# A change to a kernel

A Trainium2 kernel in Tile. Each change is traced through the code before it is run; then its result is given, and at the end why.

## The inputs

From the reference program:

~~~python
kernel_name = 'mk_adaln_attn_ffn_d1_seqx_r8_38d985'
~~~

The reference program's inputs, by name, type and shape:

~~~text
x: float32 [128, 32, 512]
itok_B_0_15: int32 [128]
itok_B_3_7: int32 [128]
L0_cond_weights: float32 [16, 32, 32]
L0_attn_w_qkv: float32 [1536, 512]
L0_attn_q_ln_w: float32 [512]
L0_attn_q_ln_b: float32 [512]
L0_attn_k_ln_w: float32 [512]
L0_attn_k_ln_b: float32 [512]
L0_attn_w_out: float32 [512, 512]
L0_cond2_weight: float32 [8, 512, 512]
L0_ffn_gate_w: float32 [512, 8]
L0_ffn_up_w: float32 [512, 1024]
L0_ffn_down_w: float32 [1024, 512]
L0_ffn_fc1_w: float32 [512, 256]
L0_ffn_fc2_w: float32 [256, 512]
L0_ffn_expert_w: float32 [256, 256]
L0_ffn_ln_gamma: float32 [512]
L0_ffn_ln_beta: float32 [512]
~~~

## The kernel

This version passes the check below.

~~~python
from contextlib import ExitStack
import numpy as np
import concourse.bass as bass
import concourse.tile as tile
from concourse import mybir
from concourse.bass import ds, ts
from concourse.masks import make_identity
from concourse._compat import with_exitstack
F32 = mybir.dt.float32
I32 = mybir.dt.int32
AF = mybir.ActivationFunctionType
ALU = mybir.AluOpType
AX = mybir.AxisListType
P = 128
B, S, D = 128, 32, 512
H, HD = 32, 16
NT = B * S
NTILE = NT // P
SEQ = P // S
DC = D // P
HC = H // DC
HQ = HC // 2
INT = 1024
FC = INT // P
LAT = 256
LC = LAT // P
NE = 8
NA = 8
NCOND = 16
GRP = 2
ROUT = (0, NE + D // 2, NE + D)
CLIP = 8.0
EPS = 1e-5
NEG = -1.0e30
@with_exitstack
def adaln_attn_ffn(
    ctx: ExitStack,
    tc: tile.TileContext,
    x: bass.AP,
    cond: bass.AP,
    adapter: bass.AP,
    cond_w: bass.AP,
    w_qkvT: bass.AP,
    ln_cols: bass.AP,
    w_outT: bass.AP,
    adapt_w: bass.AP,
    gate_w: bass.AP,
    up_w: bass.AP,
    down_w: bass.AP,
    fc1T: bass.AP,
    fc2_w: bass.AP,
    expertT: bass.AP,
    gamma: bass.AP,
    beta: bass.AP,
    attn_bias: bass.AP,
    masks: bass.AP,
    out: bass.AP,
):
    nc = tc.nc
    const = ctx.enter_context(tc.tile_pool(name="const", bufs=1))
    ps = ctx.enter_context(tc.tile_pool(name="ps", bufs=8, space=bass.MemoryType.PSUM))
    def bank(name):
        return ps.tile([P, 512], F32, tag="ps", name=name)
    ident = const.tile([P, P], F32, name="ident")
    make_identity(nc, ident)
    eps = const.tile([P, 1], F32, name="eps")
    nc.gpsimd.memset(eps, EPS)
    cond_b = const.tile([P, NTILE], I32, name="cond_b")
    nc.sync.dma_start(
        out=cond_b, in_=cond.unsqueeze(1).broadcast_to([SEQ, S, NTILE])
    )
    msk = const.tile([P, SEQ + HC], F32, name="msk")
    nc.scalar.dma_start(out=msk, in_=masks)
    chan = const.tile([P, NTILE], I32, name="chan")
    for j in range(SEQ):
        nc.gpsimd.iota(
            chan[j * S : (j + 1) * S, :], pattern=[[0, NTILE]], base=0, channel_multiplier=1
        )
    rows = const.tile([P, NTILE], I32, name="rows")
    nc.vector.scalar_tensor_tensor(
        out=rows, in0=cond_b, scalar=float(S), in1=chan, op0=ALU.mult, op1=ALU.add
    )
    m_seq = msk[:, 0:SEQ]
    m_half = const.tile([P, HQ], F32, name="m_half")
    nc.vector.tensor_tensor(
        out=m_half, in0=msk[:, SEQ : SEQ + HQ], in1=msk[:, SEQ + HQ : SEQ + HC], op=ALU.add
    )
    ids = const.tile([1, B], I32, name="ids")
    wqkv_sb = const.tile([P, DC, 3 * D], F32, name="wqkv_sb")
    lnc = const.tile([P, 4, DC], F32, name="lnc")
    qaff = const.tile([P, 2, DC], F32, name="qaff")
    bias_sb = const.tile([P, H * S], F32, name="bias_sb")
    wout_sb = const.tile([P, DC, D], F32, name="wout_sb")
    rout_sb = const.tile([P, DC, ROUT[2]], F32, name="rout_sb")
    up_sb = const.tile([P, DC, INT], F32, name="up_sb")
    down_sb = const.tile([P, FC, D], F32, name="down_sb")
    gam_sb = const.tile([P, D], F32, name="gam_sb")
    bet_sb = const.tile([P, D], F32, name="bet_sb")
    xp = ctx.enter_context(tc.tile_pool(name="xp", bufs=7))
    wp = ctx.enter_context(tc.tile_pool(name="wp", bufs=8))
    w1 = ctx.enter_context(tc.tile_pool(name="w1", bufs=1))
    w2 = ctx.enter_context(tc.tile_pool(name="w2", bufs=2))
    hp = ctx.enter_context(tc.tile_pool(name="hp", bufs=FC + 2))
    sm = ctx.enter_context(tc.tile_pool(name="sm", bufs=4))
    dram = ctx.enter_context(tc.tile_pool(name="dram", bufs=2, space=bass.MemoryType.DRAM))
    tiles = {}
    pairs = {}
    exp_t = wp.tile([P, LC, LAT], F32, tag="adw", name="exp_t")
    nc.scalar.dma_start(out=exp_t, in_=expertT.rearrange("(c p) f -> p c f", p=P))
    fc2_t = wp.tile([P, LC, D], F32, tag="adw", name="fc2_t")
    nc.scalar.dma_start(out=fc2_t, in_=fc2_w.rearrange("(c p) f -> p c f", p=P))
    fc1_t = w2.tile([P, LC, D], F32, tag="hT2", name="fc1_t")
    e2 = w2.tile([P, LC, D], F32, tag="hT2", name="e2")
    def routed_inner(l):
        pe2 = bank(f"pe2_{l}")
        for m in range(LC):
            nc.tensor.matmul(
                pe2, lhsT=exp_t[:, m, ts(l, P)], rhs=fc2_t[:, m, :],
                start=(m == 0), stop=(m == LC - 1),
            )
        nc.scalar.copy(e2[:, l, :], pe2)
    def routed_outer(c):
        pro = bank(f"pro_{c}")
        for l in range(LC):
            for g in range(DC):
                nc.tensor.matmul(
                    pro[ts(g, S), :],
                    lhsT=fc1_t[:, l, g * P + c * S : g * P + (c + 1) * S], rhs=e2[:, l, :],
                    start=(l == 0), stop=(l == LC - 1),
                )
        nc.scalar.copy(rout_sb[:, c, NE:], pro)
    def rstd_of(mv, n, name):
        std = sm.tile([P, n], F32, tag=f"std{n}", name=f"std_{name}")
        nc.scalar.activation(std, mv[:, :, 1], AF.Sqrt, bias=eps)
        r = sm.tile([P, n], F32, tag=f"rstd{n}", name=f"rstd_{name}")
        nc.vector.reciprocal(r, std)
        return r
    def load(t):
        x_t = xp.tile([P, D], F32, tag="x", name=f"x_{t}")
        nc.sync.dma_start(out=x_t, in_=x[ts(t, P), :])
        cw = sm.tile([P, S], F32, tag="cw", name=f"cw_{t}")
        nc.gpsimd.indirect_dma_start(
            out=cw,
            out_offset=None,
            in_=cond_w,
            in_offset=bass.IndirectOffsetOnAxis(ap=rows[:, t : t + 1], axis=0),
        )
        tiles[t] = {"x": x_t, "cw": cw}
    last_adapter_dma = []
    def load_adapters(t, cue=None):
        loads, regs = nc.values_load_multi_w_load_instructions(
            ids[0:1, ts(t, SEQ)], engines=[mybir.EngineType.SP], min_val=0, max_val=NA - 1
        )
        for ins in loads if last_adapter_dma else ():
            tc.add_manual_dep(
                ins.ins, last_adapter_dma[-1].ins.name,
                mybir.DependencyInfo(
                    mybir.DependencyClass.NoSync, mybir.DependencyReason.DATA
                ),
                reason="registers",
            )
        halves = []
        for half in range(2):
            row = []
            for j in range(SEQ):
                w = wp.tile([P, 2, D], F32, tag="adw", name=f"adw_{t}_{half}_{j}")
                dma = nc.sync.dma_start(
                    out=w.rearrange("p c o -> p (c o)"),
                    in_=adapt_w[ds(regs[j], 1), half, :, :].rearrange("a p f -> (a p) f"),
                )
                if cue is not None:
                    tc.add_manual_dep(
                        dma.ins, cue.ins.name,
                        mybir.DependencyInfo(
                            mybir.DependencyClass.Sync, mybir.DependencyReason.DATA
                        ),
                        reason="cue",
                    )
                    cue = None
                last_adapter_dma[:] = [dma]
                row.append(w)
            halves.append(row)
        tiles[t]["adw"] = halves
    def blend(t):
        s = tiles[t]
        s["blk"] = w2.tile([P, SEQ, S], F32, tag="blk", name=f"blk_{t}")
        nc.gpsimd.tensor_tensor(
            out=s["blk"],
            in0=s["cw"].unsqueeze(1).broadcast_to([P, SEQ, S]),
            in1=m_seq.unsqueeze(2).broadcast_to([P, SEQ, S]),
            op=ALU.mult,
        )
    def mix(t):
        s = tiles[t]
        pxc = bank(f"pxc_{t}")
        for c in range(DC):
            nc.tensor.matmul(
                pxc[:, ts(c, P)], lhsT=s["x"][:, ts(c, P)],
                rhs=s["blk"].rearrange("p a b -> p (a b)"), start=True, stop=True,
            )
        s["xcT"] = w2.tile([P, DC, P], F32, tag="xcT", name=f"xcT_{t}")
        nc.scalar.copy(s["xcT"].rearrange("p c n -> p (c n)"), pxc)
    def project(t, i, chunks=range(DC)):
        s = tiles[t]
        if chunks[0] == 0:
            if i == 0:
                s["qk"] = w2.tile([P, 2, D], F32, tag="qk", name=f"qk_{t}")
                s["v"] = w2.tile([P, D], F32, tag="v", name=f"v_{t}")
                s["mv"] = sm.tile([P, 2, 2], F32, tag="mv2", name=f"mv_{t}")
            s["pp", i] = bank(f"pqkv_{t}_{i}")
        for c in chunks:
            nc.tensor.matmul(
                s["pp", i], lhsT=s["xcT"][:, c, :], rhs=wqkv_sb[:, c, ts(i, D)],
                start=(c == 0), stop=(c == DC - 1),
            )
        if chunks[-1] < DC - 1:
            return
        nc.vector.tensor_scalar(
            out=s["qk"][:, i, :] if i < 2 else s["v"], in0=s["pp", i],
            scalar1=-CLIP, scalar2=CLIP, op0=ALU.max, op1=ALU.min,
        )
        if i < 2:
            st = sm.tile([P, 6], F32, tag="st", name=f"st_{t}_{i}")
            nc.vector.bn_stats(out=st, in_=s["qk"][:, i, :])
            nc.vector.bn_aggr(out=s["mv"][:, i, :], in_=st)
    def normalise(t):
        s = tiles[t]
        r = rstd_of(s["mv"], 2, f"qk_{t}")
        for i in range(2):
            nc.vector.tensor_scalar(
                out=s["qk"][:, i, :], in0=s["qk"][:, i, :],
                scalar1=s["mv"][:, i, 0:1], scalar2=r[:, i : i + 1],
                op0=ALU.subtract, op1=ALU.mult,
            )
    last_flip = []
    def after(ins, first):
        tc.add_manual_dep(
            ins.ins, first.ins.name,
            mybir.DependencyInfo(mybir.DependencyClass.NoSync, mybir.DependencyReason.DATA),
            reason="order",
        )
    def swap(srcs, name):
        n = len(srcs)
        blocks = w1.tile([P, DC, n, DC, S], F32, tag=f"blocks{n}", name=f"blocks_{name}")
        out = w1.tile([P, SEQ, n, DC, S], F32, tag=f"T{n}", name=f"T_{name}")
        for k, src in enumerate(srcs):
            last_flip[:] = [nc.vector.transpose(
                out=blocks[:, :, k], in_=src.rearrange("p (c i d) -> p i c d", c=DC, i=DC)
            )]
        away = dram.tile([SEQ, S, DC, n * P], F32, tag=f"away{n}", name=f"away_{name}")
        nc.sync.dma_start(
            out=away.rearrange("j d i n -> (j d) (i n)"),
            in_=blocks.rearrange("p i k c n -> p (i k c n)"),
        )
        for i in range(DC):
            nc.sync.dma_start(
                out=out[ts(i, S)].rearrange("p j k c n -> p j (k c n)"),
                in_=away[:, :, i].rearrange("j d n -> d j n"),
            )
        return out
    def flat(src, name):
        pt = bank(f"pt_{name}")
        for c in range(DC):
            nc.tensor.transpose(pt[:, ts(c, P)], src[:, ts(c, P)], ident)
        return pt.rearrange("p (c j n) -> p j c n", c=DC, j=SEQ)
    def turn(t):
        s = tiles[t]
        if t < 2 * GRP:
            s["T"] = w1.tile([P, SEQ, 2, DC, S], F32, tag="T2", name=f"T_qk_{t}")
            s["raw"] = [flat(s["qk"][:, i, :], f"{t}_{i}") for i in range(2)]
        else:
            s["T"] = swap([s["qk"][:, i, :] for i in range(2)], f"qk_{t}")
            s["raw"] = [s["T"][:, :, i] for i in range(2)]
    def scale(t):
        s = tiles[t]
        q, k = s["T"][:, :, 0], s["T"][:, :, 1]
        s["kx"] = w1.tile([P, DC, SEQ, HQ, S], F32, tag="kx", name=f"kx_{t}")
        for c in range(DC):
            nc.scalar.activation(
                k[:, :, c], s["raw"][1][:, :, c], AF.Identity,
                bias=lnc[:, 3, c : c + 1], scale=lnc[:, 2, c : c + 1],
            )
            kx = nc.vector.tensor_tensor(
                out=s["kx"][:, c],
                in0=k[:, :, c].unsqueeze(2).broadcast_to([P, SEQ, HQ, S]),
                in1=m_half.unsqueeze(1).unsqueeze(3).broadcast_to([P, SEQ, HQ, S]),
                op=ALU.mult,
            )
            if c == 0 and last_flip:
                after(kx, last_flip[-1])
        for c in range(DC):
            nc.scalar.activation(
                q[:, :, c], s["raw"][0][:, :, c], AF.Identity,
                bias=qaff[:, 1, c : c + 1], scale=qaff[:, 0, c : c + 1],
            )
    def scores(t):
        s = tiles[t]
        s["s"] = w1.tile([P, H, S], F32, tag="s", name=f"s_{t}")
        banks = [bank(f"psc_{t}_{r}") for r in range(2)]
        for c in range(DC):
            for b in range(SEQ):
                for r in range(2):
                    rows_r = slice(r * P // 2, (r + 1) * P // 2)
                    nc.tensor.matmul(
                        banks[r][ts(b, S), ts(c, HQ * S)],
                        lhsT=s["T"][rows_r, b, 0, c],
                        rhs=s["kx"][rows_r, c, b].rearrange("p h k -> p (h k)"),
                        start=True, stop=True,
                    )
        for r in range(2):
            nc.vector.tensor_tensor(
                out=s["s"].rearrange("p (c r h) k -> p r c (h k)", c=DC, r=2)[:, r],
                in0=banks[r].rearrange("p (c n) -> p c n", c=DC),
                in1=bias_sb.rearrange("p (c r n) -> p r c n", c=DC, r=2)[:, r],
                op=ALU.add,
            )
    def exponent(t):
        s = tiles[t]
        mx = sm.tile([P, H], F32, tag="mx", name=f"mx_{t}")
        s["mx"] = nc.vector.tensor_reduce(out=mx, in_=s["s"], axis=AX.X, op=ALU.max)
        nc.gpsimd.tensor_tensor(
            out=s["s"], in0=s["s"], in1=mx.unsqueeze(2).broadcast_to([P, H, S]),
            op=ALU.subtract,
        )
        s_flat = s["s"].rearrange("p h k -> p (h k)")
        nc.scalar.activation(s_flat, s_flat, AF.Exp)
    def share(t):
        s = tiles[t]
        den = sm.tile([P, H], F32, tag="den", name=f"den_{t}")
        nc.vector.tensor_reduce(out=den, in_=s["s"], axis=AX.X, op=ALU.add)
        rden = sm.tile([P, H], F32, tag="rden", name=f"rden_{t}")
        nc.vector.reciprocal(rden, den)
        nc.gpsimd.tensor_tensor(
            out=s["s"], in0=s["s"], in1=rden.unsqueeze(2).broadcast_to([P, H, S]), op=ALU.mult
        )
    def flip(t):
        s = tiles[t]
        s["pT"] = w1.tile([P, H, S], F32, tag="pT", name=f"pT_{t}")
        nc.vector.transpose(
            out=s["pT"].rearrange("p h q -> p (h q)"),
            in_=s["s"].rearrange("p h k -> p (h k)"),
        )
    def spread(t):
        s = tiles[t]
        s["vx"] = []
        for half in range(2):
            vx = w2.tile([P, H // 2, SEQ, HD], F32, tag="vx", name=f"vx_{t}_{half}")
            nc.gpsimd.tensor_tensor(
                out=vx,
                in0=s["v"][:, ts(half, D // 2)].rearrange("p (h d) -> p h d", d=HD).unsqueeze(2)
                .broadcast_to([P, H // 2, SEQ, HD]),
                in1=m_seq.unsqueeze(1).unsqueeze(3).broadcast_to([P, H // 2, SEQ, HD]),
                op=ALU.mult,
            )
            s["vx"].append(vx)
    def weigh(t):
        s = tiles[t]
        po = bank(f"po_{t}")
        for h in range(H):
            nc.tensor.matmul(
                po[ts(h % 4, S), :].rearrange(
                    "p (e b i d) -> p e i b d", e=DC, b=SEQ, d=HD
                )[:, h // 8, h // 4 % 2],
                lhsT=s["pT"][:, h, :],
                rhs=s["vx"][h // (H // 2)][:, h % (H // 2)],
                start=True, stop=True,
            )
        s["aT"] = w1.tile([P, DC, SEQ, S], F32, tag="aT", name=f"aT_{t}")
        nc.vector.transpose(
            out=s["aT"].rearrange("p e b q -> p (e b q)"), in_=po
        )
    def attend(t):
        s = tiles[t]
        pw = bank(f"pw_{t}")
        for g in range(4):
            nc.tensor.matmul(
                pw, lhsT=s["aT"][:, g].rearrange("p b q -> p (b q)"), rhs=wout_sb[:, g, :],
                start=(g == 0), stop=(g == 3),
            )
        nc.vector.tensor_tensor(out=s["x"], in0=s["x"], in1=pw, op=ALU.add)
    def turn_x(t):
        s = tiles[t]
        if t < GRP:
            s["xT"] = w1.tile([P, SEQ, 1, DC, S], F32, tag="T1", name=f"T_x_{t}")[:, :, 0]
            nc.scalar.copy(s["xT"], flat(s["x"], f"{t}_x"))
        else:
            s["xT"] = swap([s["x"]], f"x_{t}")[:, :, 0]
        nc.gpsimd.tensor_tensor(out=s["x"], in0=s["x"], in1=bet_sb, op=ALU.add)
    def adapt(t):
        s = tiles[t]
        if t % GRP == 0:
            pairs[t // GRP] = {
                "hT": w2.tile([P, DC, GRP * P], F32, tag="hT2", name=f"hT2_{t}"),
                "acts": [],
            }
        pad = bank(f"pad_{t}")
        for j in range(SEQ):
            for c in range(DC):
                for g in range(DC):
                    nc.tensor.matmul(
                        pad[ts(g, S), ts(j, P)], lhsT=s["xT"][:, j, c],
                        rhs=s["adw"][c // 2][j][:, c % 2, ts(g, P)],
                        start=(c == 0), stop=(c == DC - 1),
                    )
        nc.vector.transpose(
            out=pairs[t // GRP]["hT"][:, :, ts(t % GRP, P)].rearrange(
                "p e (j n) -> p e j n", j=SEQ
            ),
            in_=pad.rearrange("p (j e d) -> p e j d", j=SEQ, d=S),
        )
    def route(t, half):
        s = tiles[t]
        hT = pairs[t // GRP]["hT"]
        n = ROUT[half + 1] - ROUT[half]
        pr = bank(f"pr_{t}_{half}")
        for c in range(DC):
            nc.tensor.matmul(
                pr[:, :n], lhsT=hT[:, c, ts(t % GRP, P)],
                rhs=rout_sb[:, c, ROUT[half] : ROUT[half + 1]],
                start=(c == 0), stop=(c == DC - 1),
            )
        if half == 0:
            top = sm.tile([P, 8], F32, tag="top", name=f"top_{t}")
            nc.vector.max(out=top, in_=pr[:, :NE])
            s["gs"] = sm.tile([P, 1], F32, tag="gs", name=f"gs_{t}")
            nc.vector.tensor_tensor(out=s["gs"], in0=top[:, 0:1], in1=top[:, 1:2], op=ALU.add)
            s["y"] = w2.tile([P, D], F32, tag="y", name=f"y_{t}")
            nc.scalar.activation(s["y"][:, : n - NE], pr[:, NE:n], AF.Copy, scale=s["gs"])
        else:
            nc.scalar.activation(s["y"][:, D - n :], pr[:, :n], AF.Copy, scale=s["gs"])
    def up(g, f):
        pair = pairs[g]
        pu = bank(f"pu_{g}_{f}")
        for c in range(DC):
            nc.tensor.matmul(
                pu[:, : GRP * P], lhsT=up_sb[:, c, ts(f, P)], rhs=pair["hT"][:, c, :],
                start=(c == 0), stop=(c == DC - 1),
            )
        a = hp.tile([P, GRP * P], F32, tag="act", name=f"act_{g}_{f}")
        nc.scalar.activation(a, pu[:, : GRP * P], AF.Relu)
        nc.gpsimd.tensor_tensor(out=a, in0=a, in1=a, op=ALU.mult)
        pair["acts"].append(a)
    def down(t, quarter):
        s = tiles[t]
        if quarter == 0:
            s["pd"] = bank(f"pd_{t}")
        for f in range(2 * quarter, 2 * quarter + 2):
            nc.tensor.matmul(
                s["pd"], lhsT=pairs[t // GRP]["acts"][f][:, ts(t % GRP, P)],
                rhs=down_sb[:, f, :], start=(f == 0), stop=(f == FC - 1),
            )
    def total(t):
        s = tiles[t]
        y = s["y"]
        nc.vector.tensor_tensor(out=y, in0=y, in1=s["pd"], op=ALU.add)
        st = sm.tile([P, 6], F32, tag="st", name=f"stf_{t}")
        nc.vector.bn_stats(out=st, in_=y)
        mv = s["mvf"] = sm.tile([P, 1, 2], F32, tag="mv1", name=f"mvf_{t}")
        nc.vector.bn_aggr(out=mv[:, 0, :], in_=st)
    def finish(t):
        s = tiles.pop(t)
        y, mv = s["y"], s["mvf"]
        r = rstd_of(mv, 1, f"f_{t}")
        nc.vector.scalar_tensor_tensor(
            out=y, in0=y, scalar=mv[:, 0, 0:1], in1=gam_sb, op0=ALU.subtract, op1=ALU.mult
        )
        nc.vector.scalar_tensor_tensor(
            out=y, in0=y, scalar=r, in1=s["x"], op0=ALU.mult, op1=ALU.add
        )
        eng = nc.sync if t >= NTILE - GRP else nc.gpsimd
        eng.dma_start(out=out[ts(t, P), :], in_=y)
    load(0)
    for cols in ((0, 1), (2,)):
        for c in range(DC):
            for i in cols:
                nc.sync.dma_start(
                    out=wqkv_sb[:, c, ts(i, D)], in_=w_qkvT[c * P : (c + 1) * P, ts(i, D)]
                )
    load(1)
    for l in range(LC):
        routed_inner(l)
    blend(0)
    blend(1)
    mix(0)
    for c in range(DC):
        for i in range(2):
            project(0, i, (c,))
    normalise(0)
    project(0, 2)
    nc.sync.dma_start(out=lnc, in_=ln_cols)
    nc.vector.tensor_scalar_mul(qaff, lnc[:, 0:2, :], float(HD) ** -0.5)
    nc.sync.dma_start(out=fc1_t, in_=fc1T.rearrange("(c p) f -> p c f", p=P))
    nc.sync.dma_start(out=bias_sb, in_=attn_bias)
    nc.sync.dma_start(out=ids, in_=adapter)
    load(2)
    for i in range(DC):
        nc.sync.dma_start(
            out=wout_sb[ts(i, S), :, :], in_=w_outT[:, i, :].rearrange("(e r) o -> r e o", r=S)
        )
    load_adapters(0)
    load(3)
    load(4)
    nc.sync.dma_start(out=bet_sb, in_=beta.broadcast_to([P, D]))
    for g in range(DC):
        nc.sync.dma_start(
            out=rout_sb[ts(g, S), :, :NE], in_=gate_w[:, g, :].rearrange("(e d) n -> d e n", d=S)
        )
    for g in range(DC):
        nc.sync.dma_start(
            out=up_sb[ts(g, S), :, :],
            in_=up_w[g * P : (g + 1) * P, :].rearrange("(e d) f -> d e f", d=S),
        )
    mix(1)
    project(1, 0)
    turn(0)
    scale(0)
    spread(0)
    project(1, 1)
    routed_outer(0)
    routed_outer(1)
    scores(0)
    exponent(0)
    normalise(1)
    routed_outer(2)
    routed_outer(3)
    turn(1)
    project(1, 2)
    blend(2)
    share(0)
    mix(2)
    project(2, 0)
    scale(1)
    flip(0)
    project(2, 1)
    weigh(0)
    spread(1)
    scores(1)
    attend(0)
    exponent(1)
    normalise(2)
    project(2, 2)
    turn_x(0)
    turn(2)
    blend(3)
    mix(3)
    project(3, 0)
    share(1)
    scale(2)
    adapt(0)
    flip(1)
    scores(2)
    exponent(2)
    load_adapters(1, tiles[2]["mx"])
    nc.sync.dma_start(out=down_sb, in_=down_w.rearrange("(c p) f -> p c f", p=P))
    nc.sync.dma_start(out=gam_sb, in_=gamma.broadcast_to([P, D]))
    project(3, 1)
    weigh(1)
    spread(2)
    blend(4)
    route(0, 0)
    normalise(3)
    attend(1)
    share(2)
    turn(3)
    scale(3)
    turn_x(1)
    flip(2)
    route(0, 1)
    def when(ok, step, *args):
        if ok:
            step(*args)
    for t in range(GRP, NTILE + GRP):
        here, ahead, two = t < NTILE, t + 1 < NTILE, t + 2 < NTILE
        g = t // GRP - 1
        def fill(i):
            if t % GRP == 0:
                up(g, i)
            else:
                down(g * GRP + i // 4, i % 4)
        when(t + 3 < NTILE, load, t + 3)
        when(here, weigh, t)
        when(t <= NTILE, adapt, t - 1)
        when(ahead, scores, t + 1)
        when(ahead, exponent, t + 1)
        if here:
            load_adapters(t, tiles[t + 1]["mx"] if ahead else None)
        when(t > GRP and t % GRP == 0, finish, t - GRP - 1)
        when(t > GRP, route, t - GRP, 0)
        when(two, mix, t + 2)
        fill(0)
        when(two, project, t + 2, 0)
        when(ahead, share, t + 1)
        when(two, project, t + 2, 1)
        when(ahead, flip, t + 1)
        when(two, normalise, t + 2)
        when(two, turn, t + 2)
        when(here, attend, t)
        when(here, turn_x, t)
        fill(1)
        fill(2)
        fill(3)
        when(t % GRP, total, g * GRP)
        when(ahead, project, t + 1, 2)
        when(ahead, spread, t + 1)
        when(t + 3 < NTILE, blend, t + 3)
        when(t % GRP, finish, g * GRP)
        when(two, scale, t + 2)
        when(t > GRP, route, t - GRP, 1)
        for i in range(4, 8):
            fill(i)
        when(t % GRP, total, g * GRP + 1)
    finish(NTILE - 1)
def _attn_bias():
    m = np.arange(1, H + 1, dtype=np.float32) * np.float32(8.0 / H)
    slopes = np.float32(1.0) / np.power(np.float32(2.0), m)
    pos = np.arange(S)
    rel = pos[None, :] - pos[:, None]
    one = np.where(
        rel[:, None, :] <= 0,
        slopes[None, :, None] * rel[:, None, :].astype(np.float32),
        np.float32(NEG),
    ).astype(np.float32)
    return np.tile(one.reshape(S, H * S), (SEQ, 1))
def _masks():
    p = np.arange(P)
    seq = (p[:, None] // S == np.arange(SEQ)[None, :]).astype(np.float32)
    head = (p[:, None] // HD == np.arange(HC)[None, :]).astype(np.float32)
    return np.concatenate([seq, head], axis=1)
def kernel(
    x, itok_B_0_15, itok_B_3_7, L0_cond_weights, L0_attn_w_qkv, L0_attn_q_ln_w, L0_attn_q_ln_b,
    L0_attn_k_ln_w, L0_attn_k_ln_b, L0_attn_w_out, L0_cond2_weight, L0_ffn_gate_w, L0_ffn_up_w,
    L0_ffn_down_w, L0_ffn_fc1_w, L0_ffn_fc2_w, L0_ffn_expert_w, L0_ffn_ln_gamma, L0_ffn_ln_beta,
):
    import concourse.bacc as bacc
    from concourse.bass_utils import run_bass_kernel_spmd
    cols = np.stack(
        [np.asarray(a).reshape(DC, P).T
         for a in (L0_attn_q_ln_w, L0_attn_q_ln_b, L0_attn_k_ln_w, L0_attn_k_ln_b)],
        axis=1,
    )
    ad = np.asarray(L0_cond2_weight).transpose(0, 2, 1).reshape(NA, 2, 2, P, D)
    ad = ad.transpose(0, 1, 3, 2, 4).reshape(NA, 2, P, 2 * D)
    wo = np.asarray(L0_attn_w_out).T.reshape(H // 4, 4, HD, D)
    wo = wo.transpose(0, 2, 1, 3).reshape(P, 4, D)
    ins = {
        "x": np.asarray(x).reshape(NT, D),
        "cond": np.asarray(itok_B_0_15).reshape(NTILE, SEQ).T,
        "adapter": np.asarray(itok_B_3_7).reshape(1, B),
        "cond_w": np.asarray(L0_cond_weights).reshape(NCOND * S, S),
        "w_qkvT": np.asarray(L0_attn_w_qkv).T,
        "ln_cols": cols,
        "w_outT": wo,
        "adapt_w": ad,
        "gate_w": np.asarray(L0_ffn_gate_w).reshape(DC, P, NE).transpose(1, 0, 2),
        "up_w": np.asarray(L0_ffn_up_w),
        "down_w": np.asarray(L0_ffn_down_w),
        "fc1T": np.asarray(L0_ffn_fc1_w).T,
        "fc2_w": np.asarray(L0_ffn_fc2_w),
        "expertT": np.asarray(L0_ffn_expert_w).T,
        "gamma": np.asarray(L0_ffn_ln_gamma).reshape(1, D),
        "beta": np.asarray(L0_ffn_ln_beta).reshape(1, D),
        "attn_bias": _attn_bias(),
        "masks": _masks(),
    }
    nc = bacc.Bacc("TRN2", target_bir_lowering=False, num_devices=1)
    arrays, args = {}, []
    for name, a in ins.items():
        a = np.ascontiguousarray(a)
        arrays[f"in_{name}"] = a
        args.append(
            nc.dram_tensor(f"in_{name}", a.shape, mybir.dt.from_np(a.dtype), kind="ExternalInput").ap()
        )
    out = nc.dram_tensor("out", (NT, D), F32, kind="ExternalOutput").ap()
    with tile.TileContext(nc) as tc:
        adaln_attn_ffn(tc, *args, out)
    r = run_bass_kernel_spmd(nc, [arrays], core_ids=[0])
    return r.results[0]["out"].reshape(B, S, D)
~~~

## The check

Each version is built for the chip and then run in the instruction-level simulator with its race detector on. The run must end, and the outputs must be finite and agree with the reference within bounds. A version can fail by a data race, a semaphore race, a deadlock, NaN or inf, wrong values, a read of memory that it has not written, or a refusal by the build. The simulator fills memory that was never written with NaN and refuses most reads of bytes that still belong to an earlier tile. Tile gives a tile its slot at its first write; tiles of one tag take their slots in the order in which the code first writes them, while other ready work may be reordered; a deadlock over slots is found when the kernel is built.

## Change 1, to the kernel above

~~~diff
--- before.py
+++ after.py
@@ -61,16 +61,20 @@
     ps = ctx.enter_context(tc.tile_pool(name="ps", bufs=8, space=bass.MemoryType.PSUM))
     def bank(name):
         return ps.tile([P, 512], F32, tag="ps", name=name)
+    idle = const.tile([P, P], F32, name="idle")
+    nc.vector.memset(idle, 1.0)
+    pi = bank("pi")
+    for i in range(14):
+        nc.tensor.matmul(pi[:, :P], lhsT=idle, rhs=idle, start=True, stop=True)
     ident = const.tile([P, P], F32, name="ident")
     make_identity(nc, ident)
     eps = const.tile([P, 1], F32, name="eps")
     nc.gpsimd.memset(eps, EPS)
     cond_b = const.tile([P, NTILE], I32, name="cond_b")
-    nc.sync.dma_start(
+    nc.scalar.dma_start(
         out=cond_b, in_=cond.unsqueeze(1).broadcast_to([SEQ, S, NTILE])
     )
     msk = const.tile([P, SEQ + HC], F32, name="msk")
-    nc.scalar.dma_start(out=msk, in_=masks)
     chan = const.tile([P, NTILE], I32, name="chan")
     for j in range(SEQ):
         nc.gpsimd.iota(
@@ -107,8 +111,9 @@
     pairs = {}
     exp_t = wp.tile([P, LC, LAT], F32, tag="adw", name="exp_t")
     nc.scalar.dma_start(out=exp_t, in_=expertT.rearrange("(c p) f -> p c f", p=P))
+    nc.scalar.dma_start(out=msk, in_=masks)
     fc2_t = wp.tile([P, LC, D], F32, tag="adw", name="fc2_t")
-    nc.scalar.dma_start(out=fc2_t, in_=fc2_w.rearrange("(c p) f -> p c f", p=P))
+    nc.sync.dma_start(out=fc2_t, in_=fc2_w.rearrange("(c p) f -> p c f", p=P))
     fc1_t = w2.tile([P, LC, D], F32, tag="hT2", name="fc1_t")
     e2 = w2.tile([P, LC, D], F32, tag="hT2", name="e2")
     def routed_inner(l):
@@ -486,6 +491,7 @@
         for i in range(2):
             project(0, i, (c,))
     normalise(0)
+    mix(1)
     project(0, 2)
     nc.sync.dma_start(out=lnc, in_=ln_cols)
     nc.vector.tensor_scalar_mul(qaff, lnc[:, 0:2, :], float(HD) ** -0.5)
@@ -510,7 +516,6 @@
             out=up_sb[ts(g, S), :, :],
             in_=up_w[g * P : (g + 1) * P, :].rearrange("(e d) f -> d e f", d=S),
         )
-    mix(1)
     project(1, 0)
     turn(0)
     scale(0)
@@ -524,10 +529,10 @@
     routed_outer(2)
     routed_outer(3)
     turn(1)
+    blend(2)
+    mix(2)
     project(1, 2)
-    blend(2)
     share(0)
-    mix(2)
     project(2, 0)
     scale(1)
     flip(0)
@@ -538,32 +543,32 @@
     attend(0)
     exponent(1)
     normalise(2)
+    blend(3)
+    mix(3)
     project(2, 2)
     turn_x(0)
     turn(2)
-    blend(3)
-    mix(3)
     project(3, 0)
     share(1)
     scale(2)
     adapt(0)
     flip(1)
+    weigh(1)
     scores(2)
     exponent(2)
     load_adapters(1, tiles[2]["mx"])
     nc.sync.dma_start(out=down_sb, in_=down_w.rearrange("(c p) f -> p c f", p=P))
     nc.sync.dma_start(out=gam_sb, in_=gamma.broadcast_to([P, D]))
     project(3, 1)
-    weigh(1)
     spread(2)
     blend(4)
+    attend(1)
+    normalise(3)
     route(0, 0)
-    normalise(3)
-    attend(1)
     share(2)
+    turn_x(1)
     turn(3)
     scale(3)
-    turn_x(1)
     flip(2)
     route(0, 1)
     def when(ok, step, *args):
@@ -578,8 +583,8 @@
             else:
                 down(g * GRP + i // 4, i % 4)
         when(t + 3 < NTILE, load, t + 3)
+        when(t <= NTILE, adapt, t - 1)
         when(here, weigh, t)
-        when(t <= NTILE, adapt, t - 1)
         when(ahead, scores, t + 1)
         when(ahead, exponent, t + 1)
         if here:
~~~

### Trace

1. Hunks in order.
 - Hunk 1 adds `idle` (const, 512 B per partition), a vector memset, bank `pi` and 14 matmuls. It moves the `cond_b` load to the scalar queue and removes the `msk` load from its place.
 - Hunk 2 puts the `msk` load after the `exp_t` load and moves the `fc2_t` load to sync.
 - Hunks 3 and 4 move `mix(1)` before `project(0, 2)` (tags xcT, ps).
 - Hunk 5 moves `blend(2)`, `mix(2)` before `project(1, 2)`.
 - Hunk 6 moves `blend(3)`, `mix(3)` up, `weigh(1)` before `scores(2)`, `attend(1)` before `normalise(3)` and `route(0, 0)`, and `turn_x(1)` before `turn(3)`.
 - Hunk 7 swaps `adapt(t-1)` and `weigh(t)` in the loop.

2. Warm-up matmuls. `nc.vector.memset(idle, 1.0)` writes all 128x128 before PE reads them. Each output is `pi[:, :P]`, 512 B of one 2 KiB bank, with start and stop set. Nothing reads `pi`, and its slot can return after the fourteenth matmul. The ps tag has 8 slots and TensorE matmuls complete in order, so the overwrites are harmless.

3. Does 512 B more fit? Bytes per partition:
 - Large const tiles: 24576+4096+8192+8320+16384+16384+4096 = 82048.
 - xp 14336, wp 32768, w1 30720, w2 37888, hp 10240, together 125952.
 - Small const tiles without `idle` are 1572 raw, or 1632 rounded to 32 B. sm is 2480 raw, or 3200 rounded.
 - The passing total is 212052 raw or 212832 rounded, and with `idle` 212564 or 213344.
 The Trainium skill (SBUF) gives about 208 KiB usable, 212992. Raw sizes fit by 428 B; rounded sizes exceed by 352 B. The exact limit and rounding are not settled by the lines, so a refusal for space stays possible.

4. Who writes `msk` before its first read? After the change, the order in the text is: `msk = const.tile(...)`, `chan`, the iotas, `rows`, `m_seq = msk[:, 0:SEQ]`, then
 `nc.vector.tensor_tensor(out=m_half, in0=msk[:, SEQ : SEQ + HQ], in1=msk[:, SEQ + HQ : SEQ + HC], op=ALU.add)`.
 Only after the pools, and after the load of `exp_t`, comes `nc.scalar.dma_start(out=msk, in_=masks)`. `m_seq` is only a view and reads nothing. The addition to `m_half` is an instruction, and it is traced with no earlier write of `msk`.

5. Could the scheduler put the load first anyway? Dependencies follow the access history in trace order. The later DMA writes the bytes that the addition reads, so the edge is write-after-read: the load waits for the addition. Reordering ready work cannot turn that edge round. `msk` is a bufs=1 const tile with no other writer, so columns 4 to 11 are unwritten when the addition reads them. If the read were let through, those bytes would be NaN. `scale(0)` multiplies `m_half` into `kx`, so nothing masks the value. This is a read of never-written memory on every schedule.

6. The other `msk` readers: `blend(0)` reads `m_seq` after the moved DMA in the text, so it waits for the load properly. `spread` does as well. Only `m_half` is affected.

7. Queue moves. `cond_b` is still written before `rows` reads it. `fc2_t` is loaded before `routed_inner`, and Tile's semaphores follow the DMA whichever HWDGE queue issues it. Both close.

8. xcT slots (2). `mix(1)` takes the second slot while `xcT_0` is live. `mix(2)` reuses `xcT_0`, whose last reader `project(0, 2)` is earlier. `mix(3)` reuses `xcT_1`, last read by `project(1, 2)`, also earlier. blk (2): `blend(2)` follows `mix(0)`, `blend(3)` follows `mix(1)`, `blend(4)` follows `mix(2)`. No slot cycle.

9. Attention moves. `weigh(1)` reads `pT_1` from `flip(1)` and `vx` from `spread(1)`, both earlier. `aT_1` reuses `aT_0` after `attend(0)`. `attend(1)` comes after `weigh(1)` and before `turn_x(1)`. `T_x_1` reuses the single T1 slot after `adapt(0)`. These close.

10. Loop swap. At t=2, `adapt(1)` reads `xT_1` and `adw_1`, both traced earlier. At t=32, `adapt(31)` still runs while `weigh` is off. A middle t is alike, since `weigh(t)` shares no tile with `adapt(t-1)` but the ps tag, and each fills and drains one bank.

11. Weighing. The read of `msk` ahead of its only load is certain on every schedule. The space overflow is possible and would come at the build, but it rests on a rounding not shown. The forecast is a read of never-written memory at the `m_half` addition.

Verdict before the run: it reads memory that it has not written, or goes out of bounds (chance of passing: 3 in 100).

### Result

The version was refused by the build.

~~~text
ValueError: Not enough space for pool "sm" with 3.125 kb per partition, max_allocated=0 in MemoryType.SB. There was 2.625 kb per partition left
  Pool allocated at kernel.py:108
  line 680, in kernel: adaln_attn_ffn(tc, *args, out)
~~~

## Trying a fix

Step 3 found this possible refusal: `sm` needs 3.125 kb, 2.625 kb is left, and the missing 0.5 kb equals `idle`, 512 B. `idle` can borrow `bias_sb` until its load. Steps 4 and 5 found another fault: the `m_half` addition must follow the `msk` load.

~~~diff
--- before.py
+++ after.py
@@ -62,5 +62,6 @@
     def bank(name):
         return ps.tile([P, 512], F32, tag="ps", name=name)
-    idle = const.tile([P, P], F32, name="idle")
+    bias_sb = const.tile([P, H * S], F32, name="bias_sb")
+    idle = bias_sb[:, :P]
     nc.vector.memset(idle, 1.0)
     pi = bank("pi")
@@ -87,12 +88,8 @@
     m_seq = msk[:, 0:SEQ]
     m_half = const.tile([P, HQ], F32, name="m_half")
-    nc.vector.tensor_tensor(
-        out=m_half, in0=msk[:, SEQ : SEQ + HQ], in1=msk[:, SEQ + HQ : SEQ + HC], op=ALU.add
-    )
     ids = const.tile([1, B], I32, name="ids")
     wqkv_sb = const.tile([P, DC, 3 * D], F32, name="wqkv_sb")
     lnc = const.tile([P, 4, DC], F32, name="lnc")
     qaff = const.tile([P, 2, DC], F32, name="qaff")
-    bias_sb = const.tile([P, H * S], F32, name="bias_sb")
     wout_sb = const.tile([P, DC, D], F32, name="wout_sb")
     rout_sb = const.tile([P, DC, ROUT[2]], F32, name="rout_sb")
@@ -113,4 +110,7 @@
     nc.scalar.dma_start(out=exp_t, in_=expertT.rearrange("(c p) f -> p c f", p=P))
     nc.scalar.dma_start(out=msk, in_=masks)
+    nc.vector.tensor_tensor(
+        out=m_half, in0=msk[:, SEQ : SEQ + HQ], in1=msk[:, SEQ + HQ : SEQ + HC], op=ALU.add
+    )
     fc2_t = wp.tile([P, LC, D], F32, tag="adw", name="fc2_t")
     nc.sync.dma_start(out=fc2_t, in_=fc2_w.rearrange("(c p) f -> p c f", p=P))
~~~

With no `idle` tile, `const` returns to its passing size and `sm` gets its 3.125 kb, with nothing to spare shown. The `bias_sb` load overwrites all of the borrowed bytes and now waits for the fourteen matmuls; these wait only for the memset, so no cycle arises. `m_half` is written after `msk` and before `scale(0)`. The reordered hunks, until now never simulated, are the remaining risk. Chance of passing: 88 in 100.

The patched version passed the check.

The patch cures the fault: the build accepted the version, and outputs and race checks passed; it was not run on a chip. All hunks of the change stay, with `idle` now a view of `bias_sb` instead of a tile of its own. It gives up the freedom of the `bias_sb` load, which now waits for the warm-up matmuls. `down_sb`, loaded later still, could have lent the bytes too. No run tested the early `m_half` read, or any reordered hunk, alone.

## Why change 1 failed

Every SBUF pool stays reserved for the whole kernel, so the padded tiles must fit together. The refusal bears out padding: the raw sizes of the tags in the named pool add up to 2480 B, which would have fitted in the room that was left. Before the change the pools just fitted, because no tile existed for the warm-up alone. The Trainium skill (SBUF) gives the limit only as about 208 KiB.

On a chip. The build refuses this version, so no program exists and nothing reaches a chip.

The trace in hindsight. Step 3 found the place and step 11 ranked it wrongly. The padded total of 213344 B against 212992 was already over by 352, yet step 3 closed with "The exact limit and rounding are not settled by the lines", and step 11 put the `msk` read first as certain. With the limit only approximate, 512 B of permanent growth on a total that was nearly full deserved the first place. A refusal by the build also precedes any read in the simulator.

By the message the room for these tiles is slightly below the 212992 B of step 3: its other padded tiles come to 210144, and with 2688 left that makes 212832, which is 160 B less, so the excess was 512 B and not 352. The printed lines do not show where the 160 B go.

The `msk` order of steps 4 and 5 stands as read from the code, but no run reached it. The patched version does not have it: the addition into `m_half` now follows `nc.scalar.dma_start(out=msk, in_=masks)`.

To carry over. When a change enlarges an SBUF pool that stays open, in a kernel whose padded total is close to the limit, settle the padded sum first, because a refusal by the build comes before any fault a run could show.
